# A change to a kernel

A Trainium2 kernel in raw Bass. Each change is traced through the code before it is run; then its result is given, and at the end why.

## The inputs

From the reference program:

~~~python
kernel_name = 'mk_adaln_d1_jaxref_r4_c7d84d'
~~~

The reference program's inputs, by name, type and shape:

~~~text
L0_attn_x: float32 [2, 2048, 256]
L0_attn_Wqkv: float32 [256, 256]
L0_attn_temp: float32 [16, 1]
L0_attn_Wout: float32 [256, 256]
L0_attn_bout: float32 [256]
L0_ffn_g1: float32 [256]
L0_ffn_g2: float32 [256]
L0_ffn_Wq: float32 [256, 256]
L0_ffn_Wkc: float32 [64, 256]
L0_ffn_Wvc: float32 [64, 256]
L0_ffn_Wo: float32 [256, 256]
L0_ffn_Wr: float32 [8, 256]
L0_ffn_expert_bias: float32 [8]
L0_ffn_sW1: float32 [256, 256]
L0_ffn_sW2: float32 [256, 256]
L0_ffn_sW3: float32 [256, 256]
L0_ffn_eW1: float32 [8, 256, 256]
L0_ffn_eW2: float32 [8, 256, 256]
L0_ffn_eW3: float32 [8, 256, 256]
L0_c: float32 [2, 256]
L0_wmod: float32 [256, 1536]
~~~

## The kernel

This version passes the check below. Parts that the changes do not touch are left out, as marked.

~~~python
from contextlib import ExitStack
import concourse.bass as bass
from concourse import mybir
ALU = mybir.AluOpType
ACT = mybir.ActivationFunctionType
F32 = mybir.dt.float32
F32R = mybir.dt.float32r
AX = mybir.AxisListType.X
P = 128
D = 256
NB = 2
NT = 16
S = 2048
NE = 8
EPS_LN = 1e-5
EPS_RMS = 1e-6
POOL_EVERY = 4
NTI = 39
class Prog:
    def __init__(self, nc, ctx):
        self.nc, self.ctx = nc, ctx
        self.q = {k: [] for k in ("pe", "act", "dve", "pool", "sp")}
        self.sem = {k: ctx.enter_context(nc.semaphore("s_" + k)) for k in ("pe", "act", "dve", "pool")}
        self.n = {k: 0 for k in self.sem}
        self.dsem = 0
    def put(self, k, fn, waits):
        self.n[k] += 1
        self.q[k].append((flat(waits), fn, self.sem[k], 1))
        return (self.sem[k], self.n[k])
    def T(self, fn, *w):
        return self.put("pe", fn, w)
    def A(self, fn, *w):
        return self.put("act", fn, w)
    def V(self, fn, *w):
        return self.put("dve", fn, w)
    def G(self, fn, *w):
        return self.put("pool", fn, [w, (self.sem["pool"], self.n["pool"])])
    def counter(self):
        self.dsem += 1
        return [self.ctx.enter_context(self.nc.semaphore(f"d{self.dsem}")), 0]
    def dma(self, k, out, in_, *w, on=None):
        return self.start(k, lambda e: e.dma_start(out, in_), w, on)
    def start(self, k, fn, w, on=None):
        on = on or self.counter()
        on[1] += 1
        self.q[k].append((flat(w), fn, on[0], 16))
        return (on[0], 16 * on[1])
    def do(self, k, fn, *w):
        self.q[k].append((flat(w), fn, None, 0))
    def wait(self, k, *w):
        self.q[k].append((flat(w), None, None, 0))
    def play(self, k, eng):
        seen = {}
        for waits, fn, sem, inc in self.q[k]:
            for s, v in waits:
                if seen.get(s.num, 0) < v:
                    eng.wait_ge(s, v)
                    seen[s.num] = v
            if fn is not None:
                ins = fn(eng)
                if sem is not None:
                    ins.then_inc(sem, inc)
def flat(x):
    out = []
    for y in x:
        if y is None:
            continue
        if isinstance(y, list) or isinstance(y, tuple) and (not y or not isinstance(y[-1], int)):
            out += flat(y)
        else:
            out.append(y)
    return out
def bc(ap, n, axis):
    return ap.unsqueeze(axis).to_broadcast(list(ap.shape[:axis]) + [n] + list(ap.shape[axis:]))
def build(nc, I, out):
    with ExitStack() as ctx:
        _build(nc, ctx, I, out)
def _build(nc, ctx, I, out):
    pr = Prog(nc, ctx)
    T, A, V, G, dma = pr.T, pr.A, pr.V, pr.G, pr.dma
    def sb(name, shape, dt=F32, c=None):
        return (c or ctx).enter_context(nc.sbuf_tensor(name, shape, dt))
    PS = ctx.enter_context(nc.psum_tensor("PS", [P, 8, 512], F32))
    rel = {i: [] for i in range(8)}
    class Ring:
        def __init__(self, banks):
            self.banks, self.i = banks, 0
        def take(self):
            b = self.banks[self.i % len(self.banks)]
            self.i += 1
            return b
# ... lines 92 to 95 left out
    g2c = sb("g2c", [P, 2])
    eps = sb("eps", [P, 2])
    ssq2 = sb("ssq2", [P, NB * NT])
    rs2 = sb("rs2", [P, NB * NT])
    x1d = nc.dram_tensor("x1_scratch", [NB, S, D], F32, kind="Internal").ap()
# ... lines 101 to 123 left out
    xbuf = [nc.dram_tensor(f"xbuf{b}", [NTI * P, D], F32, kind="Internal").ap() for b in range(NB)]
    ybuf = [nc.dram_tensor(f"ybuf{b}", [NTI * P, D], F32, kind="Internal").ap() for b in range(NB)]
# ... lines 126 to 132 left out
    t_g2 = dma("act", g2c[:, :], I["g2"])
    t_e0 = V(lambda e: e.memset(eps[:, 0:1], EPS_LN))
    t_eps = V(lambda e: e.memset(eps[:, 1:2], EPS_RMS))
    for dc in range(2):
        t_wr = V(lambda e, dc=dc: e.tensor_scalar(wr[:, dc, :], wr[:, dc, :], g2c[:, dc:dc + 1], None, ALU.mult), t_wr0, t_g2)
    t_z = G(lambda e: e.memset(zero[:, :], 0.0))
    def tokens(ap, b):
        return ap[b].rearrange("(p t) d -> p t d", t=NT)
    W = []
    with ExitStack() as c:
        nxT = sb("nxT", [P, 2, S], c=c)
        KA0 = sb("KA0", [P, S], F32R, c=c)
        KB0 = sb("KB0", [P, S], F32R, c=c)
    W.append(sb("w0", [P, 2, 2, S]))
    with ExitStack() as c:
        Q01 = [sb(f"Q{i}", [P, S], F32R, c=c) for i in range(4)]
    with ExitStack() as c:
        NX = NG = 4
# ... lines 151 to 158 left out
        y12 = sb("y12", [P, NG, 2, D], c=c)
    W.append(sb("w1", [P, 2, 2, S]))
    wT, w2T = [w[:, 0, :, :] for w in W], [w[:, 1, :, :] for w in W]
    c3 = ExitStack()
    VH = sb("VH", [P, NB * NT, 65], F32R, c=c3)
    VL = sb("VL", [P, NB * NT, 65], F32R, c=c3)
# ... lines 165 to 174 left out
    st = sb("st", [P, 4, 6], c=c1)
    mv = sb("mv", [P, NB * NT, 2], c=c1)
    sd = sb("sd", [P, NB * NT], c=c1)
    rs = sb("rs", [P, NB * NT], c=c1)
    nm = sb("nm", [P, NB * NT], c=c1)
    NXN = 3
# ... lines 181 to 191 left out
    wouts = sb("wouts", [P, 2, NB, D], c=c1)
    mask = sb("mask", [P, 2, 16], c=c1)
    tempB = sb("tempB", [P, 16], c=c1)
    LB = sb("LB", [P, 2, NB, 16], c=c1)
    ssq = sb("ssq", [P, 2, NB, 4], c=c1)
    n2 = sb("n2", [P, 2, NB], c=c1)
    piS = sb("piS", [P, 2, NB, 4], c=c1)
    dS = sb("dS", [P, 2, NB, 4], c=c1)
    cf = sb("cf", [P, 2, NB, 3], c=c1)
    lg = sb("lg", [P, NT, 16], c=c1)
    le = sb("le", [P, NB, NT, 16], c=c1)
    lm = sb("lm", [P, NB, NT, 3], c=c1)
    hT = X2[:, 0:8, :].rearrange("p a d -> p (a d)").rearrange("p (r c n) -> p r c n", r=2, c=2)
    piE = X2[:, NT:NT + 8, :].rearrange("p (r t) d -> p r t d", r=2)
    piT = X2[:, NT + 8:2 * NT, :].rearrange("p a d -> p (a d)").rearrange("p (r c n) -> p r c n", r=2, c=2)
    junk = sb("junk", [P, 512], c=c1)
    wmod = W[1][:, :, :, :].rearrange("p a c n -> p (a c n)")[:, 0:12 * D].rearrange("p (c n) -> p c n", c=2)
    wms = I["wmod"].rearrange("(c p) n -> p c n", p=P)
    t_x = [None] * 8
    def load_x(g):
        b, i = divmod(g, 4)
        t_x[g] = dma("sp", x[:, 4 * g:4 * g + 4, :], tokens(I["x"], b)[:, 4 * i:4 * i + 4, :])
    t_c = dma("sp", cT[:, :, :], I["cT"].rearrange("(c p) b -> p c b", p=P))
    load_x(0)
    t_wm = [dma("sp", wmod[:, :, 0:512], wms[:, :, 0:512])]
    load_x(1)
    t_wq = dma("act", wqkv[:, :, :], I["wqkvT"].rearrange("(c p) n -> p c n", p=P))
    load_x(2)
    t_wm.append(dma("sp", wmod[:, :, 512:1536], wms[:, :, 512:1536]))
    for g in range(3, 8):
        load_x(g)
    t_mk = dma("act", mask[:, :, :], I["mask"].rearrange("(c p) n -> p c n", p=P))
    t_tp = dma("act", tempB[:, :], I["temp"].rearrange("h o -> o h").to_broadcast([P, 16]))
    t_wo = dma("act", wout[:, :, :], I["woutT"].rearrange("(c p) n -> p c n", p=P))
    t_bo = dma("act", boutB[:, :], I["bout"].unsqueeze(0).to_broadcast([P, D]))
    t_wk = dma("act", wk[:, :, :], I["wkcT2"].rearrange("(c p) n -> p c n", p=P))
    t_wv = dma("act", wv[:, :, :], I["wvcT"].rearrange("(c p) n -> p c n", p=P))
    t_wqp = dma("act", wqp[:, :, :], I["wqT"].rearrange("(c p) n -> p c n", p=P))
    t = G(lambda e: e.memset(VH[:, :, 64:65].bitcast(F32), 1.0))
    t_one = G(lambda e: e.memset(VL[:, :, 64:65].bitcast(F32), 0.0), t)
    ring = Ring([0, 1, 2, 3, 4, 5, 6, 7])
    t_modc, t_gab, t_rows, t_mr = [], {}, {0: [], 1: []}, []
    gt_free = [None]
    t_sil = {}
    def silu():
        t = A(lambda e: e.activation(sc[:, :, :], cT[:, :, :], ACT.Exp, scale=-1.0), t_c)
        t = V(lambda e: e.tensor_scalar_add(sc[:, :, :], sc[:, :, :], 1.0), t)
        t = V(lambda e: e.reciprocal(sc[:, :, :], sc[:, :, :]), t)
        t_sil[0] = V(lambda e: e.tensor_tensor(sil[:, :, :], sc[:, :, :], cT[:, :, :], ALU.mult), t)
        t_sil[1] = V(lambda e: e.tensor_copy(silB[:, :, :, :], bc(sil[:, :, :], P, 3)), t_sil[0])
    def mod_cols():
        k = ring.take()
        def f(e):
            for i in range(2):
                for j in range(2):
                    for c in range(2):
                        mm = e.matmul(PS[:, k, (i * 2 + j) * 2:(i * 2 + j) * 2 + 2],
                                      wmod[:, c, i * D + j * P:i * D + j * P + P], sil[:, c, :],
                                      start=(c == 0), stop=(c == 1))
            return mm
        t = T(f, t_wm[0], t_sil[0], rel[k])
        pm = PS[:, k, 0:8].rearrange("p (i j b) -> p i j b", i=2, j=2)
        t_modc.append(V(lambda e: e.tensor_copy(modc[:, 0, :, :], pm[:, 0, :, :]), t))
        t_modc.append(V(lambda e: e.tensor_scalar_add(modc[:, 1, :, :], pm[:, 1, :, :], 1.0), t))
        rel[k] = list(t_modc)
        t_mr.append(t)
    def away(src, dst, t_mr):
        t1 = V(lambda e: e.tensor_scalar(gtmp[:, 0, :], src, 0.0, 2.0, ALU.is_ge, ALU.mult), t_mr, gt_free[0])
        t2 = V(lambda e: e.tensor_scalar(gtmp[:, 1, :], src, -1.0, None, ALU.mult), t_mr, gt_free[0])
        t2 = V(lambda e: e.scalar_tensor_tensor(gtmp[:, 1, :], src, 0.25, gtmp[:, 1, :], ALU.max, ALU.max), t2)
        gt_free[0] = V(lambda e: e.scalar_tensor_tensor(dst, gtmp[:, 0, :], -1.0, gtmp[:, 1, :], ALU.add, ALU.mult), t1, t2)
        return gt_free[0]
    def mod_rows(b, n):
        k = ring.take()
        def f(e):
            for c in range(2):
                mm = e.matmul(PS[:, k, :], silB[:, c, b, :], wmod[:, c, 2 * D + n * 512:2 * D + n * 512 + 512],
                              start=(c == 0), stop=(c == 1))
            return mm
        t = T(f, t_wm, t_sil[1], rel[k])
        t_mr.append(t)
        if n == 0:
            t1 = away(PS[:, k, 0:D], rows[:, b, 0, :], t)
            t2 = V(lambda e: e.tensor_copy(rows[:, b, 1, :], PS[:, k, D:512]), t)
            t_gab[b] = V(lambda e: e.tensor_tensor(gab[:, b, :], rows[:, b, 0, :], boutB[:, :], ALU.mult), t1, t_bo)
        else:
            t1 = V(lambda e: e.tensor_scalar_add(rows[:, b, 2, :], PS[:, k, 0:D], 1.0), t)
            t2 = away(PS[:, k, D:512], gb[:, b, :], t)
        t_rows[b] += [t1, t2]
        rel[k] = [t1, t2]
    t_bn, t_xn, ln_done = {}, {}, [None]
    xn_free = [None] * NXN
    xn_i = [0]
    def stats(key, g, src):
        ts = slice(4 * g, 4 * g + 4)
        for i in range(4):
            ta = V(lambda e, i=i: e.bn_stats(st[:, i, :], x[:, 4 * g + i, :]), src(), ln_done[0])
        for i in range(4):
            tb = V(lambda e, i=i: e.bn_aggr(mv[:, 4 * g + i, :], st[:, i, :]), ta)
        ln_done[0] = tb
        t_bn[key, g] = A(lambda e: e.activation(sd[:, ts], mv[:, ts, 1], ACT.Sqrt, bias=eps[:, 0:1]), tb, t_eps)
    def norm1(g):
        ts = slice(4 * g, 4 * g + 4)
        q = xn_i[0] % NXN
        xn_i[0] += 1
        t1 = V(lambda e: e.reciprocal(rs[:, ts], sd[:, ts]), t_bn[1, g])
        for i in range(4):
            n = 4 * g + i
            t = V(lambda e, i=i, n=n: e.tensor_scalar(xn[:, q, i, :], x[:, n, :], mv[:, n, 0:1], rs[:, n:n + 1],
                                                      ALU.subtract, ALU.mult), t1, xn_free[q])
        t_xn[1, g] = (q, t)
    hT_free = [None, None]
    t_h, t_w = {}, {0: [], 1: []}
    def turn(g):
        b, r = g // 4, g % 2
        q, tx = t_xn[1, g]
        t_h[g] = []
        for dc in range(2):
            k = ring.take()
            def tr(e, dc=dc, k=k):
                for i in range(4):
                    mm = e.transpose(PS[:, k, i * P:i * P + P], xn[:, q, i, dc * P:dc * P + P], ident[:, :])
                return mm
            t = T(tr, tx, t_id, rel[k])
            xn_free[q] = t
            t = A(lambda e, dc=dc, k=k: e.activation(hT[:, r, dc, :], PS[:, k, :], ACT.Identity,
                                                     bias=modc[:, 0, dc, b:b + 1], scale=modc[:, 1, dc, b:b + 1]),
                  t, t_modc, hT_free[r])
            rel[k] = [t]
            t_h[g].append(t)
    def project(g):
        b, r = g // 4, g % 2
        cols = slice(g % 4 * 512, g % 4 * 512 + 512)
        for oc in range(2):
            k = ring.take()
            def f(e, oc=oc, k=k):
                for dc in range(2):
                    mm = e.matmul(PS[:, k, :], wqkv[:, dc, oc * P:oc * P + P], hT[:, r, dc, :], start=(dc == 0), stop=(dc == 1))
                return mm
            tm = T(f, t_h[g], t_wq, rel[k])
            ta = A(lambda e, oc=oc, k=k: e.activation(w2T[b][:, oc, cols], PS[:, k, :], ACT.Square,
                                                      accum_out=ssq[:, oc, b, g % 4:g % 4 + 1]), tm, t_mr if b else None)
            tv = V(lambda e, oc=oc, k=k: e.tensor_copy(wT[b][:, oc, cols], PS[:, k, :]), ta)
            rel[k] = [tv]
            t_w[b].append(tv)
        hT_free[r] = tm
    t_mt, t_lb, t_le, t_pi = [], {}, {}, {}
    t_xp = {}
    lg_free = [None]
    def add_bias(b):
        t_xp[b] = G(lambda e: e.tensor_tensor(x[:, b * NT:b * NT + NT, :], x[:, b * NT:b * NT + NT, :],
                                              bc(gab[:, b, :], NT, 1), ALU.add), t_gab[b], t_w[b], t_x, t_xp.get(b - 1))
    def scales(b):
        if b == 0:
            t_mt.append(V(lambda e: e.tensor_tensor(mask[:, :, :], mask[:, :, :], bc(tempB[:, :], 2, 1), ALU.mult), t_mk, t_tp))
        t = V(lambda e: e.tensor_reduce(n2[:, :, b], ssq[:, :, b, :], AX, ALU.add), t_w[b])
        t = V(lambda e: e.tensor_scalar(n2[:, :, b], n2[:, :, b], 1e-24, None, ALU.max), t)
        t = V(lambda e: e.reciprocal(n2[:, :, b], n2[:, :, b]), t)
        for oc in range(2):
            t_lb[b] = V(lambda e, oc=oc: e.tensor_scalar(LB[:, oc, b, :], mask[:, oc, :], n2[:, oc, b:b + 1], None,
                                                         ALU.mult), t, t_mt)
    def logits(b):
        k = ring.take()
        pl = PS[:, k, 0:256].rearrange("p (t h) -> p t h", h=16)
        def f(e):
            for i in range(NT):
                for oc in range(2):
                    mm = e.matmul(pl[:, i, :], w2T[b][:, oc, i * P:i * P + P], LB[:, oc, b, :],
                                  start=(oc == 0), stop=(oc == 1))
            return mm
        tl = T(f, t_lb[b], rel[k])
        t = V(lambda e: e.tensor_reduce(lm[:, b, :, 0], pl, AX, ALU.max), tl)
        t = V(lambda e: e.tensor_tensor(lg[:, :, :], pl, bc(lm[:, b, :, 0], 16, 2), ALU.subtract), t, lg_free[0])
        rel[k] = [t]
        lg_free[0] = t_le[b] = A(lambda e: e.activation(le[:, b, :, :], lg[:, :, :], ACT.Exp), t)
    def softmax(b):
        t = V(lambda e: e.tensor_reduce(lm[:, b, :, 1], le[:, b, :, :], AX, ALU.add), t_le[b])
        t = V(lambda e: e.reciprocal(lm[:, b, :, 2], lm[:, b, :, 1]), t)
        t_pi[b] = V(lambda e: e.tensor_tensor(le[:, b, :, :], le[:, b, :, :], bc(lm[:, b, :, 2], 16, 2), ALU.mult), t)
    t_pE, t_pT, t_d = {}, {}, {0: [], 1: []}
    pE_free, pT_free = [None, None], [[], []]
    t_junk = [None]
    def spread_pi(b, g):
        r = g % 2
        t_pE[b, g] = A(lambda e: e.activation(
            piE[:, r, :, :].rearrange("p t (h d) -> p (t h) d", d=16),
            bc(le[:, b, 4 * g:4 * g + 4, :].rearrange("p t h -> p (t h)"), 16, 2), ACT.Copy), t_pi[b], pE_free[r])
    def turn_pi(b, g):
        r = g % 2
        t_pT[b, g] = []
        for oc in range(2):
            k = ring.take()
            def tr(e, oc=oc, k=k):
                for i in range(4):
                    mm = e.transpose(PS[:, k, i * P:i * P + P], piE[:, r, i, oc * P:oc * P + P], ident[:, :])
                return mm
            t = T(tr, t_pE[b, g], rel[k])
            pE_free[r] = t
            t = A(lambda e, oc=oc, k=k: e.activation(piT[:, r, oc, :], PS[:, k, :], ACT.Copy,
                                                     accum_out=piS[:, oc, b, g:g + 1]), t, pT_free[r])
            rel[k] = [t]
            t_pT[b, g].append(t)
            t_d[b].append(t)
    def dots(b, g):
        r = g % 2
        cols = slice(g * 512, g * 512 + 512)
        pT_free[r] = []
        for oc in range(2):
            t_junk[0] = V(lambda e, oc=oc: e.tensor_tensor_reduce(
                out=junk[:, :], in0=piT[:, r, oc, :], in1=w2T[b][:, oc, cols], scale=1.0, scalar=0.0,
                op0=ALU.mult, op1=ALU.add, accum_out=dS[:, oc, b, g:g + 1]), t_pT[b, g][oc], t_junk[0])
            t = V(lambda e, oc=oc: e.tensor_tensor(wT[b][:, oc, cols], wT[b][:, oc, cols], piT[:, r, oc, :], ALU.mult),
                  t_pT[b, g][oc], t_w[b])
            pT_free[r] += [t_junk[0], t]
            t_d[b] += [t_junk[0], t]
    t_wg, t_x1, t_o = {}, {}, {}
    def fold(b):
        t1 = V(lambda e: e.tensor_reduce(cf[:, :, b, 0], piS[:, :, b, :], AX, ALU.add), t_d[b])
        t2 = V(lambda e: e.tensor_reduce(cf[:, :, b, 1], dS[:, :, b, :], AX, ALU.add), t_d[b])
        t = V(lambda e: e.tensor_scalar_add(cf[:, :, b, 0], cf[:, :, b, 0], 1e-8), t1)
        t = V(lambda e: e.reciprocal(cf[:, :, b, 0], cf[:, :, b, 0]), t)
        t = V(lambda e: e.tensor_tensor(cf[:, :, b, 1], cf[:, :, b, 1], cf[:, :, b, 0], ALU.mult), t, t2)
        t = V(lambda e: e.tensor_scalar_add(cf[:, :, b, 1], cf[:, :, b, 1], 1.0), t)
        t = V(lambda e: e.reciprocal(cf[:, :, b, 2], cf[:, :, b, 1]), t)
        for oc in range(2):
            t1 = V(lambda e, oc=oc: e.tensor_scalar(wouts[:, oc, b, :], wout[:, oc, :], cf[:, oc, b, 2:3], -1.0,
                                                    ALU.mult, ALU.mult), t, t_wo)
        for oc in range(2):
            t_wg[b] = V(lambda e, oc=oc: e.tensor_tensor(wouts[:, oc, b, :], wouts[:, oc, b, :], rows[:, b, 0, :],
                                                         ALU.mult), t1, t_rows[b])
    def oproj(b, i):
        k = ring.take()
        def f(e):
            for j in range(2):
                n = (2 * i + j) * P
                for oc in range(2):
                    mm = e.matmul(PS[:, k, j * D:j * D + D], wT[b][:, oc, n:n + P], wouts[:, oc, b, :],
                                  start=(oc == 0), stop=(oc == 1))
            return mm
        t = T(f, t_wg[b], t_d[b], rel[k])
        t_o[b] = t
        n = b * NT + 2 * i
        t = V(lambda e: e.tensor_tensor(x[:, n:n + 2, :], PS[:, k, :].rearrange("p (t d) -> p t d", d=D),
                                        x[:, n:n + 2, :], ALU.add), t, t_xp[b])
        rel[k] = [t]
# ... lines 437 to 439 left out
    def norm2(g):
        b = g // 4
        ts = slice(4 * g, 4 * g + 4)
        q = xn_i[0] % NXN
        xn_i[0] += 1
        t = V(lambda e: e.reciprocal(rs[:, ts], sd[:, ts]), t_bn[2, g])
        t = V(lambda e: e.scalar_tensor_tensor(nm[:, ts], mv[:, ts, 0], -1.0, rs[:, ts], ALU.mult, ALU.mult), t)
        for i in range(4):
            n = 4 * g + i
            ta = A(lambda e, i=i, n=n: e.activation(xn[:, q, i, :], x[:, n, :], ACT.Identity, bias=nm[:, n:n + 1],
                                                    scale=rs[:, n:n + 1]), t, xn_free[q])
        t_xn[2, g] = (q, ta)
    def shift2(g):
        b = g // 4
        ts = slice(4 * g, 4 * g + 4)
        q, t = t_xn[2, g]
        t = V(lambda e: e.tensor_tensor(xn[:, q, :, :], xn[:, q, :, :], bc(rows[:, b, 2, :], 4, 1), ALU.mult), t, t_rows[b])
        t_xn[2, g] = (q, G(lambda e: e.tensor_tensor(X2[:, ts, :], xn[:, q, :, :], bc(rows[:, b, 1, :], 4, 1), ALU.add), t,
                           t_rows[b], t_d[1] if b else hT_free))
    def squares(g):
        ts = slice(4 * g, 4 * g + 4)
        q, t = t_xn[2, g]
        for i in range(4):
            n = 4 * g + i
            sq = A(lambda e, i=i, n=n: e.activation(xn[:, q, i, :], X2[:, n, :], ACT.Square, accum_out=ssq2[:, n:n + 1]), t)
        xn_free[q] = sq
        t_sq[g] = A(lambda e: e.activation(rs2[:, ts], ssq2[:, ts], ACT.Sqrt, bias=eps[:, 1:2], scale=1.0 / D), sq)
    def rsqrt2(g):
        ts = slice(4 * g, 4 * g + 4)
        t_h2[g] = V(lambda e: e.reciprocal(rs2[:, ts], rs2[:, ts]), t_sq[g])
    def spill(b):
        t_sp.append(dma("sp", tokens(x1d, b), x[:, b * NT:b * NT + NT, :], [t_x1[8 * b + i] for i in range(8)]))
    QA = [Q01[i][:, :] for i in range(2)]
    QB = [Q01[i][:, :] for i in range(2, 4)]
    KA, KB = [KA0[:, :]], [KB0[:, :]]
# ... lines 475 to 478 left out
    def minus_one(b):
        t_neg[b] = G(lambda e: e.memset(KB[b][64:65, :].bitcast(F32), -1.0), k_free(b))
    def k_free(b):
        return t_o[0] if b == 0 else t_p1
    st_nx = [None, None]
    t_nxT = {}
# ... lines 485 to 489 left out
    def staged(*stages):
        return [lambda i=i, n=n, f=f: f(i - n) for i in range(NT + len(stages) - 1) for n, f in enumerate(stages)
                if 0 <= i - n < NT]
    def nx_jobs(b):
        held = {}
        def scale(i):
            n = b * NT + i
            s = cnt[0] % 2
            cnt[0] += 1
            nxT_free[b] = [t_last_q[0]] if b else [t_o[0]]
            held[i] = s, V(lambda e: e.tensor_scalar(nx[:, s, :], X2[:, n, :], rs2[:, n:n + 1], None, ALU.mult),
                           t_h2[n // 4], st_nx[s])
        def job(i):
            s, t = held[i]
            k = ring.take()
            def tr(e):
                for dc in range(2):
                    mm = e.transpose(PS[:, k, dc * P:dc * P + P], nx[:, s, dc * P:dc * P + P], ident[:, :])
                return mm
            t = T(tr, t, rel[k])
            st_nx[s] = t
            for dc in range(2):
                t2 = A(lambda e, dc=dc: e.activation(nxT[:, dc, i * P:i * P + P], PS[:, k, dc * P:dc * P + P], ACT.Copy,
                                                     scale=g1c[:, dc:dc + 1]), t, t_g1, nxT_free[b])
            rel[k] = [t2]
            t_nxT[b, i] = t2
        return staged(scale, job)
    def k_jobs(b):
        def job(c):
            k = ring.take()
            def mmk(e):
                for dc in range(2):
                    mm = e.matmul(PS[:, k, :], wk[:, dc, :], nxT[:, dc, c * 512:c * 512 + 512], start=(dc == 0), stop=(dc == 1))
                return mm
            t = T(mmk, t_wk, t_nxT[b, 4 * c + 3], rel[k])
            cols = slice(c * 512, c * 512 + 512)
            ta = A(lambda e: e.activation(KA[b][0:64, cols], PS[0:64, k, :], ACT.Copy), t, k_free(b))
            ta = A(lambda e: e.activation(KB[b][0:64, cols], PS[0:64, k, :], ACT.Copy), t)
            th = V(lambda e: e.tensor_copy(ktm[64:128, :].bitcast(F32R), PS[64:128, k, :]), ta, ktm_free[0])
            tv = V(lambda e: e.tensor_tensor(KA[b][64:128, cols], PS[64:128, k, :], ktm[64:128, :], ALU.subtract), th)
            ktm_free[0] = tv
            rel[k] = [tv]
            t_k[b, c] = tv
        return [lambda c=c: job(c) for c in range(4)]
    def v_jobs(b):
        def job(c):
            k = ring.take()
            def mmv(e):
                for i in range(4):
                    for dc in range(2):
                        mm = e.matmul(PS[:, k, i * 64:i * 64 + 64], nxT[:, dc, (4 * c + i) * P:(4 * c + i + 1) * P],
                                      wv[:, dc, :], start=(dc == 0), stop=(dc == 1))
                return mm
# ... lines 543 to 550 left out
    def q_jobs(b, pair):
        def job(c):
            k = ring.take()
            def mmq(e):
                for dc in range(2):
                    mm = e.matmul(PS[:, k, :], wqp[:, dc, pair * P:pair * P + P], nxT[:, dc, c * 512:c * 512 + 512],
                                  start=(dc == 0), stop=(dc == 1))
                return mm
            t = T(mmq, t_wqp, t_nxT[b, 4 * c + 3], rel[k])
            t_last_q[b] = t
            if b == 0 and pair == 0:
                q_free[0] = q_free[1] = t_o[1]
            cols = slice(c * 512, c * 512 + 512)
            for j in range(2):
                s, r = (4 * b + 2 * pair + j) % 3, slice(64 * j, 64 * j + 64)
                ta = A(lambda e, s=s, r=r: e.activation(QA[s][0:64, cols], PS[r, k, :], ACT.Copy), t, q_free[s])
                ta = A(lambda e, s=s, r=r: e.activation(QA[s][64:128, cols], PS[r, k, :], ACT.Copy), t)
                tv = V(lambda e, s=s, r=r: e.tensor_tensor(QB[s][0:64, cols], PS[r, k, :], qaf[s][r, cols], ALU.subtract),
                       ta, q_free[s])
                t_q[b, 2 * pair + j, c] = tv
            rel[k] = [tv]
        return [lambda c=c: job(c) for c in range(4)]
    t_last_q = {}
    MJ = {}
# ... lines 575 to 581 left out
        def job(i, c):
            k = ring.take()
            t = T(lambda e: e.matmul(PS[:, k, :], QA[qs][:, i * P:i * P + P], KA[b][:, c * 512:c * 512 + 512],
                                     start=True, stop=True), t_q[b, h, i // 4], t_k[b, c], rel[k])
            t = V(lambda e: e.tensor_reduce(mx[:, s, i % 8, c:c + 1], PS[:, k, :], AX, ALU.max), t, mx_free[s])
            rel[k] = [t]
            last[:] = [t]
        def rest():
            pass
        def close1():
            mx_free[s] = V(lambda e: e.tensor_reduce(m16[:, s, :], mx[:, s, :, :], AX, ALU.max), last, m_free[s])
        def close2():
            k = ring.take()
            t = T(lambda e: e.transpose(PS[0:8, k, 0:P], m16[:, s, :], ident[:, :]), mx_free[s], rel[k])
            t = V(lambda e: e.tensor_copy(mT[:, s, :], PS[0:8, k, 0:P]), t, m_free[s])
            rel[k] = [t]
            t_m[bh, half] = dma("sp", QB[qs][64:65, half * 1024:half * 1024 + 1024].bitcast(F32),
                                mT[:, s, :].bitcast(F32), t, q_free[qs])
            m_free[s] = t_m[bh, half]
# ... lines 601 to 622 left out
    SB = [(0, 1), (2, 3)]
    pt_free, ph_free, pl_free = [None] * 2, [None] * 3, [None] * 3
    state = {}
    NSTEP = 32
    NMJ = 36
# ... lines 628 to 632 left out
        def f(e):
            for n in range(2):
                q0 = qc * 1024 + n * 512
                e.matmul(PS[:, bk[n], :], KA[b][:, kc * P:kc * P + P], QA[qs][:, q0:q0 + 512], start=True, stop=False)
            for n in range(2):
                q0 = qc * 1024 + n * 512
                mm = e.matmul(PS[:, bk[n], :], KB[b][0:65, kc * P:kc * P + P], QB[qs][0:65, q0:q0 + 512],
                              start=False, stop=True)
            return mm
# ... lines 642 to 647 left out
        rel[bk[0]], rel[bk[1]] = [t], [t]
# ... lines 649 to 652 left out
    def low(put, gs):
        p, r = gs % 2, gs % 3
        t, th = state[gs]
        pt_free[p] = put(lambda e: e.tensor_tensor(PL[:, r, :], PT[:, p, :], phf[:, r, :], ALU.subtract), th, t, pl_free[r], t_p1)
        state[gs] = (th, pt_free[p])
    def av(gs, n):
# ... lines 659 to 662 left out
        r = gs % 3
        c = slice(n * 512, n * 512 + 512)
        def f(e):
            e.matmul(PS[0:65, 4 + n, :], VH[:, b * NT + kc, :], PH[:, r, c], start=(kc == 0), stop=False)
            e.matmul(PS[0:65, 4 + n, :], VL[:, b * NT + kc, :], PH[:, r, c], start=False, stop=False)
            return e.matmul(PS[0:65, 4 + n, :], VH[:, b * NT + kc, :], PL[:, r, c], start=False, stop=(kc == 15))
        t = T(f, th, tl, t_v[b, kc // 4], rel[4 + n] if kc == 0 else None)
        if n == 1:
            ph_free[r] = pl_free[r] = t
# ... lines 672 to 676 left out
    def spread(jobs, a, b):
        return [(a + (b - a) * i / len(jobs), j) for i, j in enumerate(jobs)]
    def main(bh, jobs):
        jobs = sorted(jobs, key=lambda x: x[0])
        for i in range(NSTEP):
            gs = bh * NSTEP + i
# ... lines 683 to 696 left out
    def zero_fill():
        for b in range(NB):
            zv = xbuf[b].rearrange("(n p a) d -> n p a d", p=P, a=3)
            for n in range(NTI // 3):
                t_zf[:] = [dma("sp", zv[n], bc(zero[:, :], 3, 1), t_z, t_p1, on=c_z)]
# ... lines 702 to 708 left out
    def b8(ap):
        return bc(ap, NE, 2)
    def norm_jobs(b):
        def job(i):
            n = b * NT + i
            s = cnt[0] % 2
            cnt[0] += 1
            sqt[0] = A(lambda e: e.activation(nx[:, s, :], X2[:, n, :], ACT.Square, accum_out=ssq2[:, n:n + 1]),
                       t_X2[n], st_nx[s], sqt[0])
            st_nx[s] = sqt[0]
        def close():
            ts = slice(b * NT, b * NT + NT)
            t = A(lambda e: e.activation(rs2[:, ts], ssq2[:, ts], ACT.Sqrt, bias=eps[:, 1:2], scale=1.0 / D), sqt[0],
                  (pr.sem["dve"], pr.n["dve"]))
            t_rs[b] = V(lambda e: e.reciprocal(rs2[:, ts], rs2[:, ts]), t)
        return [lambda i=i: job(i) for i in range(NT)] + [close]
    def rlog_jobs(b):
        held = {}
        def scale(i):
            n = b * NT + i
            s = cnt[0] % 2
            cnt[0] += 1
            held[i] = s, V(lambda e: e.tensor_scalar(nx[:, s, :], X2[:, n, :], rs2[:, n:n + 1], None, ALU.mult), t_rs[b],
                           st_nx[s])
# ... lines 733 to 735 left out
            def tr(e):
                for dc in range(2):
                    mm = e.transpose(PS[:, k, dc * P:dc * P + P], nx[:, s, dc * P:dc * P + P], ident[:, :])
                return mm
# ... lines 740 to 745 left out
        def second(i):
            s, t = held[i]
            k = ring.take()
            def mm(e):
                for dc in range(2):
                    m = e.matmul(PS[:, k, 0:NE], xT[:, s, dc, :], wr[:, dc, :], start=(dc == 0), stop=(dc == 1))
                return m
            t = T(mm, t, t_wr, rel[k])
            xT_free[s] = t
            t_rl[b] = V(lambda e: e.tensor_tensor(r_l[:, i, :], PS[:, k, 0:NE], ebB[:, :], ALU.add), t, t_eb, r_free[0])
            rel[k] = [t_rl[b]]
        return staged(scale, first, second)
    def route_jobs(b):
        held = {}
        return [lambda: choose(b, held), lambda: None, lambda: None, lambda: place(b, held)]
    def choose(b, held):
# ... lines 762 to 767 left out
        for r, (oh, col) in enumerate(((oh1, 2), (oh2, 3))):
# ... lines 769 to 773 left out
            if r == 0:
                t = V(lambda e: e.scalar_tensor_tensor(r_q[:, :, :], oh1[:, :, :], -4.0, r_q[:, :, :], ALU.mult, ALU.add), t)
        tm = V(lambda e: e.tensor_tensor(r_M[:, :, :], oh1[:, :, :].rearrange("p t e -> p e t"),
                                         oh2[:, :, :].rearrange("p t e -> p e t"), ALU.add), t)
        t = V(lambda e: e.tensor_tensor(rm[:, 5, :], rm[:, 3, :], rm[:, 2, :], ALU.subtract), t)
        t = A(lambda e: e.activation(rm[:, 5, :], rm[:, 5, :], ACT.Exp), t)
        t = V(lambda e: e.tensor_scalar_add(rm[:, 6, :], rm[:, 5, :], 1.0), t)
        t = V(lambda e: e.reciprocal(gate[:, b, 0, :], rm[:, 6, :]), t)
        t_gate[b] = V(lambda e: e.tensor_tensor(gate[:, b, 1, :], rm[:, 5, :], gate[:, b, 0, :], ALU.mult), t)
        held["M"] = tm
    def place(b, held):
        k = ring.take()
        def count(e):
            mv_ = r_M[:, :, :].rearrange("p e t -> p (e t)")
            e.matmul(PS[:, k, 0:128], tri[:, 0, :], mv_, start=True, stop=True)
            return e.matmul(PS[:, k, 128:256], tri[:, 1, :], mv_, start=True, stop=True)
        tc = T(count, held["M"], t_tri, rel[k])
        pre = PS[:, k, 0:128].rearrange("p (e t) -> p e t", t=NT)
        tot = PS[:, k, 128:256].rearrange("p (e t) -> p e t", t=NT)
        t = V(lambda e: e.tensor_copy(r_s[:, :, :], tot), tc)
        tn = V(lambda e: e.tensor_reduce(r_e[:, 0, :], r_s[:, :, :], AX, ALU.add), t)
        t1 = V(lambda e: e.memset(r_e[:, 5, :], 1.0), t)
        t1 = V(lambda e: e.memset(r_c[:, :, :], 1.0), t1)
        t1 = V(lambda e: e.tensor_tensor_scan(r_c[:, :, :].rearrange("p e t -> p (e t)"),
                                              r_c[:, :, :].rearrange("p e t -> p (e t)"),
                                              r_s[:, :, :].rearrange("p e t -> p (e t)"), 0.0, ALU.mult, ALU.add), t1)
        t1 = V(lambda e: e.tensor_tensor(r_c[:, :, :], r_c[:, :, :], r_s[:, :, :], ALU.subtract), t1)
        t1 = V(lambda e: e.tensor_tensor(r_c[:, :, :], r_c[:, :, :], pre, ALU.add), t1)
        rel[k] = [t1]
        t = V(lambda e: e.tensor_scalar_add(r_i[:, :], r_e[:, 0, :], 127.0), tn)
        t = V(lambda e: e.tensor_scalar(r_i[:, :], r_i[:, :], 7, 7, ALU.arith_shift_right, ALU.logical_shift_left), t)
        t = V(lambda e: e.tensor_copy(r_e[:, 1, :], r_i[:, :]), t)
        t = V(lambda e: e.tensor_tensor_scan(r_e[:, 2, :], r_e[:, 5, :], r_e[:, 1, :], 0.0, ALU.mult, ALU.add), t, t1)
        te = t
        t = V(lambda e: e.tensor_tensor(r_e[:, 3, :], r_e[:, 1, :], r_e[:, 0, :], ALU.subtract), t)
        t = V(lambda e: e.tensor_tensor_scan(r_e[:, 4, :], r_e[:, 5, :], r_e[:, 3, :], 0.0, ALU.mult, ALU.add), t)
        t = V(lambda e: e.tensor_tensor(r_e[:, 4, :], r_e[:, 4, :], r_e[:, 3, :], ALU.subtract), t)
        t = V(lambda e: e.tensor_tensor(r_c[:, :, :], r_c[:, :, :], bc(r_e[:, 4, :], NT, 2), ALU.add), t, t1)
        for j, oh in enumerate((oh1, oh2)):
            t2 = V(lambda e, oh=oh: e.tensor_tensor(r_M[:, :, :], oh[:, :, :].rearrange("p t e -> p e t"), r_c[:, :, :],
                                                    ALU.mult), t, tc)
            t2 = V(lambda e, j=j: e.tensor_reduce(rm[:, 7, :], r_M[:, :, :].rearrange("p e t -> p t e"), AX, ALU.add), t2)
            t = V(lambda e, j=j: e.tensor_copy(slot[:, b, j, :], rm[:, 7, :]), t2)
        t_slot[b] = t
        t = V(lambda e: e.tensor_tensor(r_t[:, :, :], bc(r_e[0:1, 2, :], NTI, 1), bc(thr[:, :], NE, 2), ALU.is_le), te, t_thr)
        t = V(lambda e: e.tensor_reduce(r_v[:, :], r_t[:, :, :], AX, ALU.add), t)
        t_texp[b] = V(lambda e: e.tensor_scalar(texp[:, b, :], r_v[:, :], float(NE - 1), None, ALU.min), t)
        r_free[0] = t_texp[b]
    t_slot, t_texp = {}, {}
    c_sc = [pr.counter() for _ in range(NB)]
    def scatter_jobs(b):
        def job(i):
            n = b * NT + i
            s = cnt[0] % 2
            cnt[0] += 1
            t = V(lambda e: e.tensor_scalar(nx[:, s, :], X2[:, n, :], rs2[:, n:n + 1], None, ALU.mult), t_rs[b], st_nx[s])
            for j in range(2):
                on = c_nx[s]
                t2 = pr.start("pool", lambda e, j=j: e.indirect_dma_start(
                    out=xbuf[b], out_offset=bass.IndirectOffsetOnAxis(ap=slot[:, b, j, i:i + 1], axis=0),
                    in_=nx[:, s, :], in_offset=None), [t, t_slot[b], t_zf], on)
            st_nx[s] = t2
            t_nxs[n] = t
            t_sc[b] = [(c[0], 16 * c[1]) for c in c_nx]
        return [lambda i=i: job(i) for i in range(NT)]
    t_nxs = {}
    c_nx = [pr.counter(), pr.counter()]
    wst = nxT[:, :, :].rearrange("p c n -> p (c n)")[:, 0:4 * 768].rearrange("p (s c n) -> p s c n", s=2, c=2)
    wsh = KA0[:, 0:2 * 768].rearrange("p (c n) -> p c n", c=2)
    wsl = KB0[:, 0:2 * 768].rearrange("p (c n) -> p c n", c=2)
    wd = I["wexp"].rearrange("e (c p) n -> e p c n", p=P)
    c_w = [pr.counter(), pr.counter()]
    t_raw, t_wsp, f_wst = {}, {}, [[], []]
    order = [NE] + list(range(NE))
    def load_w(ex):
        s = order.index(ex) % 2
        t_raw[ex] = dma("sp", wst[:, s, :, :], wd[ex], f_wst[s], t_last_q[1], on=c_w[s])
    def split_w(ex, hi, lo, free):
        s = order.index(ex) % 2
        t_wsp[ex] = []
        def rows(dc):
            t = t_raw[ex]
            t1 = A(lambda e: e.activation(hi[:, dc, 0:512], wst[:, s, dc, 0:512], ACT.Copy, scale=g2c[:, dc:dc + 1]),
                   t, t_g2, free)
            t_wsp[ex].append(V(lambda e: e.scalar_tensor_tensor(
                lo[:, dc, 0:512], wst[:, s, dc, 0:512], g2c[:, dc:dc + 1], hi[:, dc, 0:512].bitcast(F32),
                ALU.mult, ALU.subtract), t1, free))
        def last():
            t1 = A(lambda e: e.activation(hi[:, :, 512:768], wst[:, s, :, 512:768], ACT.Copy), t_raw[ex], free)
            t_wsp[ex].append(V(lambda e: e.tensor_tensor(lo[:, :, 512:768], wst[:, s, :, 512:768],
                                                         hi[:, :, 512:768].bitcast(F32), ALU.subtract), t1, free))
            f_wst[s] = list(t_wsp[ex])
            nxt = order.index(ex) + 2
            if nxt < len(order):
                load_w(order[nxt])
        return [lambda: rows(0), lambda: rows(1), last]
    def shared_jobs():
        def loads():
            load_w(NE)
            load_w(0)
        return [loads] + [lambda: None] * 4 + split_w(NE, wsh, wsl, t_b0)
    plan = []
    def at(t, f, *args):
        plan.append((t, len(plan), lambda: f(*args)))
    at(0, silu)
    at(8, mod_cols)
    for i in range(4):
        at(20 + 5 * i, mod_rows, i // 2, i % 2)
    for g in range(8):
        at(6 + 5.3 * g, stats, 1, g, lambda g=g: t_x[g])
        at(9 + 5.3 * g, norm1, g)
        at(12 + 5.3 * g, turn, g)
        at(16 + 5.3 * g, project, g)
    for b, t0 in ((0, 37), (1, 58)):
        at(t0, scales, b)
        at(t0 + 1, add_bias, b)
        at(t0 + 2, logits, b)
        at(t0 + 7, softmax, b)
        for g in range(4):
            at(t0 + 9 + 3 * g, spread_pi, b, g)
            at(t0 + 11 + 3 * g, turn_pi, b, g)
            at(t0 + 13 + 3 * g, dots, b, g)
        at(t0 + 23.5, fold, b)
        for i in range(8):
            at(t0 + 25 + 1.8 * i, oproj, b, i)
        at(t0 + 41, spill, b)
        for g in range(4 * b, 4 * b + 4):
            t1 = t0 + 30 + 3.6 * (g % 4)
            at(t1, stats, 2, g, lambda g=g: [t_x1[2 * g], t_x1[2 * g + 1]])
            at(t1 + 3, norm2, g)
            at(t1 + 5, shift2, g)
            at(t1 + 8, squares, g)
            at(t1 + 9.5, rsqrt2, g)
    at(80, minus_one, 0)
    for i, f in enumerate(nx_jobs(0)):
        at(89 + 0.5 * i, f)
    for c in range(4):
        at(94 + 4 * c, k_jobs(0)[c])
        at(95 + 4 * c, v_jobs(0)[c])
        at(102 + 4 * c, q_jobs(0, 0)[c])
    for i, f in enumerate(max_jobs(0, 0)):
        at(116 + 0.6 * i, f)
    for _, _, f in sorted(plan, key=lambda y: y[:2]):
        f()
    t_p1 = t_sp + [t_h2[g] for g in range(8)] + [(pr.sem[k], pr.n[k]) for k in pr.sem]
    c1.close()
    QA2 = sb("QA2", [P, S], F32R, c=c3)
    QB2 = sb("QB2", [P, S], F32R, c=c3)
    KA1 = sb("KA1", [P, S], F32R, c=c3)
    KB1 = sb("KB1", [P, S], F32R, c=c3)
    PT = sb("PT", [P, 2, 1024], c=c3)
    PH = sb("PH", [P, 3, 1024], F32R, c=c3)
    PL = sb("PL", [P, 3, 1024], F32R, c=c3)
    O = sb("O", [65, S], c=c3)
    woa = sb("woa", [65, 4, 257], c=c3)
    QA.append(QA2[:, :])
    QB.append(QB2[:, :])
    KA.append(KA1[:, :])
    KB.append(KB1[:, :])
    qaf.append(QA[2].bitcast(F32))
    phf = PH[:, :, :].bitcast(F32)
    q_free[2] = t_p1
    t_woa = dma("sp", woa[:, :, :], I["woA"], t_p1)
    minus_one(1)
    zero_fill()
    ring = Ring([6, 7])
    NXJ = nx_jobs(1)
    qk(0)
    for bh in range(8):
        b, h = bh // 4, bh % 4
        jobs = spread(max_jobs(0, 1), 0, 40) if bh == 0 else spread(proj_jobs(bh - 1), 4, 46)
        if h % 2:
            nb, npair = (b, 1) if h == 1 else (b + 1, 0)
            if nb < NB:
                jobs += spread(q_jobs(nb, npair), 0, 16)
        if bh == 1:
            jobs += spread([lambda j=j: NXJ[j]() for j in range(2 * NT)], 20, 92)
        if bh == 2:
            jobs += spread([lambda j=j, f=f: f(1)[j]() for f in (k_jobs, v_jobs) for j in range(4)], 0, 80)
        if bh == 4:
            jobs += spread(norm_jobs(0), 48, 92)
        if bh == 5:
            jobs += spread(rlog_jobs(0), 0, 92)
        if bh == 6:
            jobs += spread(shared_jobs(), 70, 92)
        if bh == 6:
            jobs += spread(route_jobs(0), 4, 16) + spread(scatter_jobs(0), 24, 84)
        if bh < 7:
            at = 40 if bh == 0 else 17 if h % 2 else 2
            mid = (at + 92) / 2
            jobs += spread([lambda j=j, bh=bh: MJ[bh + 1, 0][j]() for j in range(NMJ)], at, mid)
            jobs += spread([lambda j=j, bh=bh: MJ[bh + 1, 1][j]() for j in range(NMJ)], mid, 92)
            for hf in range(2):
                MJ[bh + 1, hf] = max_jobs(bh + 1, hf)
        main(bh, jobs)
        if bh == 3:
            t_b0 = (pr.sem["pe"], pr.n["pe"])
    av(8 * NSTEP - 1, 0)
    av(8 * NSTEP - 1, 1)
    t_main = (pr.sem["pe"], pr.n["pe"])
    ring = Ring([6, 7, 0, 1, 2, 3, 4, 5])
    for j in proj_jobs(7):
        j()
    t_p3 = [t_main, t_X2[31], (pr.sem["pe"], pr.n["pe"]), (pr.sem["act"], pr.n["act"]), (pr.sem["dve"], pr.n["dve"])]
    c3.close()
    c4 = ExitStack()
    wh = sb("wh", [P, NE, 2, 768], F32R, c=c4)
    wl = sb("wl", [P, NE, 2, 768], F32R, c=c4)
    xhf = xh[:, :, :, :].bitcast(F32)
    hhf = hh[:, :, :, :].bitcast(F32)
    xo = nxT[:, 1, 1024:2048].rearrange("p (s d) -> p s d", d=D)
    def split_jobs(ex):
        return split_w(ex, wh[:, ex, :, :], wl[:, ex, :, :], t_p3)
    tiles = ([(None, i) for i in range(NT)] + [(0, i) for i in range(NTI)] + [(1, i) for i in range(NTI)]
             + [(None, NT + i) for i in range(NT)])
    NTL = len(tiles)
    tring, hring, yring = Ring([0, 1]), Ring([3, 4]), Ring([5, 6])
    ring = Ring([2, 7])
    c_x = [pr.counter() for _ in range(NX)]
    c_y = [pr.counter() for _ in range(3)]
    f_xg, f_x, f_sg, f_hg, f_h, f_yo = [t_p3] * NX, [t_p3] * 3, [t_p3] * 2, [t_p3] * 2, [t_p3] * 3, [t_p3] * 3
    d_xg, d_x, d_hg, d_h = {}, {}, {}, {}
    t_ys = {}
    t_yo = {0: [], 1: []}
    regs = {}
    def expert(s, e):
        return None if tiles[s][0] is None else regs[s]
    def fetch(s):
        g, i = tiles[s]
        q = s % NX
        if g is None:
            d_xg[s] = V(lambda e: e.tensor_scalar(xg[:, q, :], X2[:, i, :], rs2[:, i:i + 1], None, ALU.mult),
                        t_rs[i // NT], f_xg[q], t_p3)
        else:
            d_xg[s] = dma("sp", xg[:, q, :], xbuf[g][i * P:i * P + P, :], t_sc[g], t_zf, f_xg[q], t_p3, on=c_x[q])
    def split_x(s):
        q, r = s % NX, s % 3
        k = tring.take()
        def tr(e):
            for dc in range(2):
                mm = e.transpose(PS[:, k, dc * P:dc * P + P], xg[:, q, dc * P:dc * P + P], ident[:, :])
            return mm
        t = T(tr, d_xg[s], rel[k])
        f_xg[q] = t
        pv = PS[:, k, 0:256].rearrange("p (c n) -> p c n", c=2)
        ta = A(lambda e: e.activation(xh[:, r, :, :], pv, ACT.Copy), t, f_x[r])
        tv = V(lambda e: e.tensor_tensor(xl[:, r, :, :], pv, xhf[:, r, :, :], ALU.subtract), ta, f_x[r])
        rel[k] = [tv]
        d_x[s] = tv
    def up(s):
        r, q = s % 3, s % 2
# ... lines 1025 to 1027 left out
            def ld(e):
                regs[s] = e.value_load(texp[0:1, g, i:i + 1], min_val=0, max_val=NE - 1)
            pr.do("pe", ld, t_texp[g])
        def f(e):
            ex = expert(s, e)
            n = 0
            for dc in range(2):
                for w, a in ((0, xh), (0, xl), (1, xh)):
                    mm = e.matmul(PS[:, k, :], a[:, r, dc, :], wsel(w, ex, dc, 0, 512), start=(n == 0), stop=(n == 5))
                    n += 1
            return mm
        t = T(f, d_x[s], t_wsp[NE] if g is None else [t_wsp[ex] for ex in range(NE)], rel[k])
        f_x[r] = t
        ta = A(lambda e: e.activation(sg[:, q, :], PS[:, k, 0:256], ACT.Silu), t, f_sg[q])
        tv = V(lambda e: e.tensor_tensor(hg[:, q, :], PS[:, k, 256:512], sg[:, q, :], ALU.mult), ta, f_hg[q])
        f_sg[q] = tv
        rel[k] = [tv]
        d_hg[s] = tv
    def wsel(w, ex, dc, a, b):
        if ex is None:
            return (wsh, wsl)[w][:, dc, a:b]
        return (wh, wl)[w][:, bass.ds(ex, 1), dc, a:b].rearrange("p o n -> p (o n)")
    def split_h(s):
        q, r = s % 2, s % 3
        k = tring.take()
        def tr(e):
            for dc in range(2):
                mm = e.transpose(PS[:, k, dc * P:dc * P + P], hg[:, q, dc * P:dc * P + P], ident[:, :])
            return mm
        t = T(tr, d_hg[s], rel[k])
        f_hg[q] = t
        pv = PS[:, k, 0:256].rearrange("p (c n) -> p c n", c=2)
        ta = A(lambda e: e.activation(hh[:, r, :, :], pv, ACT.Copy), t, f_h[r])
        tv = V(lambda e: e.tensor_tensor(hl[:, r, :, :], pv, hhf[:, r, :, :], ALU.subtract), ta, f_h[r])
        rel[k] = [tv]
        d_h[s] = tv
    def down(s):
        g, i = tiles[s]
        r = s % 3
        k = yring.take()
        def f(e):
            ex = expert(s, e)
            n = 0
            for fc in range(2):
                for a, w in ((hh, 0), (hh, 1), (hl, 0)):
                    mm = e.matmul(PS[:, k, 0:256], a[:, r, fc, :], wsel(w, ex, fc, 512, 768), start=(n == 0), stop=(n == 5))
                    n += 1
            return mm
        t = T(f, d_h[s], rel[k])
        f_h[r] = t
        if g is None:
            t = V(lambda e: e.tensor_tensor(X2[:, i, :], PS[:, k, 0:256], X2[:, i, :], ALU.add), t, t_nxs[i], d_xg[s])
            t_X2[i] = t
        else:
            t = A(lambda e: e.activation(yo[:, r, :], PS[:, k, 0:256], ACT.Copy), t, f_yo[r])
            f_yo[r] = dma("act", ybuf[g][i * P:i * P + P, :], yo[:, r, :], t, on=c_y[r])
            t_yo[g] = [f_yo[x] for x in range(3)]
        rel[k] = [t]
# ... lines 1086 to 1092 left out
    def gather(n):
        b, i, s = n // NT, n % NT, n % NG
        d_xo[n] = dma("sp", xo[:, s, :], tokens(x1d, b)[:, i, :], f_xo[s], t_sp, on=c_xo[s])
        for j in range(2):
            d_g[n] = pr.start("pool", lambda e, j=j: e.indirect_dma_start(
                out=y12[:, s, j, :], out_offset=None, in_=ybuf[b],
                in_offset=bass.IndirectOffsetOnAxis(ap=slot[:, b, j, i:i + 1], axis=0)),
                [t_yo[b], f_g[s], t_slot[b]], c_g[s])
    def finish(n):
        b, i, s = n // NT, n % NT, n % NG
        t = V(lambda e: e.scalar_tensor_tensor(X2[:, n, :], y12[:, s, 0, :], gate[:, b, 0, i:i + 1], X2[:, n, :],
                                               ALU.mult, ALU.add), d_g[n], t_gate[b], t_X2[n])
        t = V(lambda e: e.scalar_tensor_tensor(X2[:, n, :], y12[:, s, 1, :], gate[:, b, 1, i:i + 1], X2[:, n, :],
                                               ALU.mult, ALU.add), t)
        f_g[s] = t
        t = V(lambda e: e.tensor_tensor(X2[:, n, :], X2[:, n, :], gb[:, b, :], ALU.mult), t)
        t = V(lambda e: e.tensor_tensor(X2[:, n, :], X2[:, n, :], xo[:, s, :], ALU.add), t, d_xo[n])
        f_xo[s] = t
        t_fin.append(dma("sp", tokens(out, b)[:, i, :], X2[:, n, :], t, on=c_out))
    def combine_jobs(b):
        def job(i):
            if i < NT:
                gather(b * NT + i)
            if i >= NG - 1:
                finish(b * NT + i - NG + 1)
        return [lambda i=i: job(i) for i in range(NT + NG - 1)]
# ... lines 1119 to 1123 left out
    for s in range(-2, NTL + 2):
        for at, n, make in side:
            if s == at:
                todo.append((n, make()))
        if s == -2:
            for q in range(2):
# ... lines 1130 to 1150 left out
    def _(eng):
        pr.play("sp", eng)
    @block.scalar
    def _(eng):
        pr.play("act", eng)
    @block.vector
    def _(eng):
        pr.play("dve", eng)
    @block.gpsimd
    def _(eng):
        pr.play("pool", eng)
    @block.tensor
    def _(eng):
        pr.play("pe", eng)
def kernel(**inputs):
# ... lines 1166 to 1169 left out
    def tr(w):
        return np.ascontiguousarray(np.swapaxes(w, -1, -2))
# ... lines 1172 to 1193 left out
    I, feeds = {}, {}
    for n, v in arrays.items():
        v = np.ascontiguousarray(v)
        feeds["in_" + n] = v
        I[n] = nc.dram_tensor("in_" + n, v.shape, mybir.dt.from_np(v.dtype), kind="ExternalInput").ap()
    out = nc.dram_tensor("out_0", (NB, S, D), F32, kind="ExternalOutput").ap()
# ... lines 1200 to 1203 left out
~~~

## The check

Each version is built for the chip and then run in the instruction-level simulator with its race detector on. The run must end, and the outputs must be finite and agree with the reference within bounds. A version can fail by a data race, a semaphore race, a deadlock, NaN or inf, wrong values, a read of memory that it has not written, or a refusal by the build. The simulator fills memory that was never written with NaN and refuses most reads of bytes that still belong to an earlier tile.

## Change 1, to the kernel above

~~~diff
--- before.py
+++ after.py
@@ -289,7 +289,10 @@
         for i in range(4):
             tb = V(lambda e, i=i: e.bn_aggr(mv[:, 4 * g + i, :], st[:, i, :]), ta)
         ln_done[0] = tb
-        t_bn[key, g] = A(lambda e: e.activation(sd[:, ts], mv[:, ts, 1], ACT.Sqrt, bias=eps[:, 0:1]), tb, t_eps)
+        t_bn[key, g] = tb
+    def root(key, g):
+        ts = slice(4 * g, 4 * g + 4)
+        t_bn[key, g] = A(lambda e: e.activation(sd[:, ts], mv[:, ts, 1], ACT.Sqrt, bias=eps[:, 0:1]), t_bn[key, g], t_eps)
     def norm1(g):
         ts = slice(4 * g, 4 * g + 4)
         q = xn_i[0] % NXN
@@ -331,9 +334,9 @@
             tm = T(f, t_h[g], t_wq, rel[k])
             ta = A(lambda e, oc=oc, k=k: e.activation(w2T[b][:, oc, cols], PS[:, k, :], ACT.Square,
                                                       accum_out=ssq[:, oc, b, g % 4:g % 4 + 1]), tm, t_mr if b else None)
-            tv = V(lambda e, oc=oc, k=k: e.tensor_copy(wT[b][:, oc, cols], PS[:, k, :]), ta)
-            rel[k] = [tv]
-            t_w[b].append(tv)
+            tv = V(lambda e, oc=oc, k=k: e.tensor_copy(wT[b][:, oc, cols], PS[:, k, :]), tm, t_mr if b else None)
+            rel[k] = [ta, tv]
+            t_w[b] += [ta, tv]
         hT_free[r] = tm
     t_mt, t_lb, t_le, t_pi = [], {}, {}, {}
     t_xp = {}
@@ -878,32 +881,34 @@
     at(0, silu)
     at(8, mod_cols)
     for i in range(4):
-        at(20 + 5 * i, mod_rows, i // 2, i % 2)
+        at(22 + 4.6 * i, mod_rows, i // 2, i % 2)
     for g in range(8):
-        at(6 + 5.3 * g, stats, 1, g, lambda g=g: t_x[g])
-        at(9 + 5.3 * g, norm1, g)
-        at(12 + 5.3 * g, turn, g)
-        at(16 + 5.3 * g, project, g)
-    for b, t0 in ((0, 37), (1, 58)):
+        at(2.8 + 4.6 * g, stats, 1, g, lambda g=g: t_x[g])
+        at(3.4 + 4.6 * g, root, 1, g)
+        at(7.4 + 4.6 * g, norm1, g)
+        at(12.2 + 4.6 * g, turn, g)
+        at(16.9 + 4.6 * g, project, g)
+    for b, t0 in ((0, 35), (1, 54)):
         at(t0, scales, b)
-        at(t0 + 1, add_bias, b)
-        at(t0 + 2, logits, b)
-        at(t0 + 7, softmax, b)
+        at(t0 + 0.5, add_bias, b)
+        at(t0 + 1, logits, b)
+        at(t0 + 6, softmax, b)
         for g in range(4):
-            at(t0 + 9 + 3 * g, spread_pi, b, g)
-            at(t0 + 11 + 3 * g, turn_pi, b, g)
-            at(t0 + 13 + 3 * g, dots, b, g)
-        at(t0 + 23.5, fold, b)
+            at(t0 + 8 + 3 * g, spread_pi, b, g)
+            at(t0 + 10 + 3 * g, turn_pi, b, g)
+            at(t0 + 12 + 3 * g, dots, b, g)
+        at(t0 + 22, fold, b)
         for i in range(8):
-            at(t0 + 25 + 1.8 * i, oproj, b, i)
+            at(t0 + 24 + 1.8 * i, oproj, b, i)
         at(t0 + 41, spill, b)
         for g in range(4 * b, 4 * b + 4):
-            t1 = t0 + 30 + 3.6 * (g % 4)
+            t1 = t0 + 29 + 3.6 * (g % 4)
             at(t1, stats, 2, g, lambda g=g: [t_x1[2 * g], t_x1[2 * g + 1]])
+            at(t1 + 1.8, root, 2, g)
             at(t1 + 3, norm2, g)
-            at(t1 + 5, shift2, g)
-            at(t1 + 8, squares, g)
-            at(t1 + 9.5, rsqrt2, g)
+            at(t1 + 6, shift2, g)
+            at(t1 + 9, squares, g)
+            at(t1 + 11, rsqrt2, g)
     at(80, minus_one, 0)
     for i, f in enumerate(nx_jobs(0)):
         at(89 + 0.5 * i, f)
~~~

### Trace

1. Hunks, in order.
 - `stats` loses its ACT Sqrt. A new `root(key, g)` issues it, reading `mv` and `eps`, writing `sd`, and replacing `t_bn[key, g]`.
 - In `project`, the DVE copy `tv` waits `tm` (plus `t_mr` when b is 1) instead of `ta`. `rel[k]` and `t_w[b]` now hold both tokens. Touched: bank k of `PS`, `wT`, `w2T`, `ssq`.
 - The plan times shift for `mod_rows`, phase one, the two batch chains and phase-two normalisation. `root` gets its own slots.

2. Does `root` always run between `stats` and its reader? Key 1: stats at 2.8+4.6g, root at 3.4+4.6g, norm1 at 7.4+4.6g. For g=0 that is 2.8, 3.4, 7.4; g=4: 21.2, 21.8, 25.8; g=7: 35.0, 35.6, 39.6. Key 2: t1, t1+1.8, t1+3. The argument `t_bn[key, g]` is evaluated when `root` runs and holds the last `bn_aggr` token, so `sd` is written after `mv`. The reciprocal then waits the ACT token. `eps` is covered by `t_eps`. This closes.

3. Can `stats(2,g)` overwrite `mv` while `root(1,g)` reads it? It waits `t_x1`, which follows `t_xp[b]`, which waits `t_w[b]`; that follows turn, norm1 and root. The chain is complete, since every `project` token waits `t_h[g]`.

4. Is `wmod` overwritten too early? It occupies flat floats 0..3071 of `W[1]`. Calls to `mod_rows` fall at 22, 26.6, 31.2 and 35.8, while `project(4)` falls at 35.3. The last call, `mod_rows(1,1)`, is therefore now issued after `project(4)`, whose `t_mr` lacks it.
 Its reads are `wmod[:, c, 1024:1536]`: floats 1024..1535 for c=0 and 2560..3071 for c=1. `project(4)` writes `wT[1][:, oc, 0:512]`: floats 0..511 and 2048..2559. Its `w2T[1]` output starts at 4096. No byte overlaps.
 `project(5)` at 39.9 writes 512..1023 and 2560..3071, and by then `t_mr` has all five tokens. The 2048..2559 piece belongs to the n=0 rows, last read by the call at 31.2, whose token `project(4)` does wait. The inversion is harmless by address.

5. Do the hT and xn slots have their release tokens when reused? turn(g) at 12.2+4.6g needs `hT_free` from project(g-2), at 7.7+4.6g: issued. norm1(g+3) at 21.2+4.6g follows turn(g). norm2(g+3) at t1+13.8 follows squares(g) at t1+9. Across batches, the last squares of batch 0 is at 83.8 and the next use of that slot is later than norm2(4) at 86. Slots hold.

6. Are the batch chains complete at call time? scales(0) at 35 follows project(3) at 30.7; scales(1) at 54 follows project(7) at 49.1. `t_gab[1]` exists from 31.2, before 54.5. dots(b,3) is at t0+21, fold at t0+22, first oproj at t0+24. For batch 0: 56, 57, 59. turn_pi(g+2) at t0+16+3g follows dots(g) at t0+12+3g.
 stats(2, group j) at t0+29+3.6j needs oproj 2j+1 at t0+25.8+3.6j: present. spill at t0+41 follows oproj 7 at t0+36.6.

7. What about overlays in `X2` and the old `W` regions? shift2(0) at 70 follows project(7) and waits `hT_free`. shift2(4) at 89 follows dots(1,3) at 75 and waits all of `t_d[1]`. nx_jobs(0) at 89 follows rsqrt2(3) at 85.8 and oproj(0,7) at 71.6. q_jobs at 102 follows oproj(1,7) at 90.6. rsqrt2(7) at 104.8 precedes construction of `t_p1`. Every wait names a previously issued token, so the static queues form no cycle.

8. Are all readers of the split `project` outputs protected? Formerly `tv` implied `ta`. Now `t_w[b] += [ta, tv]` carries both to the `ssq` reduction, `logits` through `t_lb`, and `add_bias`. `rel[k] = [ta, tv]` makes the next matmul into bank k wait for both readers. Data dependencies are preserved.

9. Are the two readers of bank k ordered with each other? ACT executes `activation(w2T[b][:, oc, cols], PS[:, k, :], ACT.Square, ...)` after `tm`. DVE executes `tensor_copy(wT[b][:, oc, cols], PS[:, k, :])`, also after `tm`. For project(0), oc=0, both waits open on the same PE increment, and both stream all 512 columns of the same bank across all 128 partitions. Nothing separates them: the old `ta` wait is gone and no data flows from one to the other.
 The Trainium skill's PSUM page says that ScalarE and VectorE touching the same bank and quadrant together collide, reads against reads included; the hardware neither arbitrates nor stalls, and readers mostly get wrong data. Taking turns is therefore required. The same pair recurs for oc=1, for g=4 and for g=7.

10. Could queue timing keep them apart? ACT also has turn(g+1), roots and later Square calls; DVE has statistics and norm copies. These loads are not a wait in either direction. In project(0) the next DVE item after the oc=0 copy is the oc=1 copy, and both engines can sit waiting for the same PE count. A 512-column stream on each takes hundreds of nanoseconds, so overlap is likely.
 Some other printed shared-bank code orders its engines: `k_jobs` makes `th` wait `ta`, although it reads other partitions and does not need the values ACT wrote. That does not decide how a checker treats two reads, but the removed edge was the sole protection here.

11. Partly left-out code in `max_jobs`, `v_jobs` and `q_jobs` is not altered and does not decide the finding. No allocation grows.

12. Weighing: the retiming closes everywhere, including the `mod_rows`/`project(4)` inversion, which is safe by addresses. The one fault is the unordered ACT and DVE access to one PSUM bank in every `project` call, first met at g=0. The remaining doubt is whether a pair of reads is reported. The forecast is a PSUM bank conflict, before any numerical comparison.

Verdict before the run: it fails with a data race (chance of passing: 38 in 100).

### Result

The version failed with a data race.

~~~text
PsumBankConflict: PSUM bank conflict (core 0): Activation READ(PS) and the earlier DVE READ(PS) both use PSUM bank 5, partitions 0-31, and nothing orders them: the earlier instruction is DVE instruction #58 and engine Activation is only synchronized with DVE instructions through #44.
Prior Instruction I-3674 : DVE TensorCopy wait:S[s_pe]>=6 out=[dt.float32@w0_set:[[8192, 128], [1, 512]]] in=[dt.float32@PS_set+2560:[[4096, 128], [1, 512]]]  update:S[s_dve]++1
Current Instruction I-478 : ACT Activation wait:S[s_pe]>=6 out=[dt.float32@w0_set+4096:[[8192, 128], [1, 512]], dt.float32@ssq_set:[[16, 128], [1, 1]]] in=[dt.float32@PS_set+2560:[[4096, 128], [1, 512]], 0, 1, 0] func=ActivationFunctionType.Square  update:S[s_act]++1
~~~

## Trying a fix

Step 9 found this fault. DVE instruction #58, the `wT` copy, and the Activation Square with `ssq` both wait `s_pe` >= 6 and read `PS` bank 5; Activation knows DVE only through #44. Restoring the copy's wait on `ta` orders every such pair and keeps the `root` split and retiming.

~~~diff
--- before.py
+++ after.py
@@ -335,5 +335,5 @@
             ta = A(lambda e, oc=oc, k=k: e.activation(w2T[b][:, oc, cols], PS[:, k, :], ACT.Square,
                                                       accum_out=ssq[:, oc, b, g % 4:g % 4 + 1]), tm, t_mr if b else None)
-            tv = V(lambda e, oc=oc, k=k: e.tensor_copy(wT[b][:, oc, cols], PS[:, k, :]), tm, t_mr if b else None)
+            tv = V(lambda e, oc=oc, k=k: e.tensor_copy(wT[b][:, oc, cols], PS[:, k, :]), ta)
             rel[k] = [ta, tv]
             t_w[b] += [ta, tv]
~~~

The copy now starts after the Square on its bank, and through `ta` it also follows `tm` and, for batch 1, `t_mr`. Activation never waits for the copy of the same `oc`, so no cycle arises. Other printed shared-bank readers are already ordered or stay on one engine. The remaining risk is a fault in the new plan times that the conflict hid; the late `mod_rows(1, 1)` reads only columns that `project(4)` does not write, so that risk looks small. Chance of passing: 92 in 100.

The patched version passed the check.

The run passed: the restored wait orders each Square and copy pair in `project`, and the retimed plan with `root` shows no hidden fault; the patched version was not run on a chip. The patch cures the fault. It gives up the overlap of the two readers, which that hunk had allowed. With `tv` behind `ta`, listing `ta` beside `tv` in `rel[k]` and `t_w[b]` is now redundant but harmless. The try's sentence that the other printed shared-bank readers are ordered or stay on one engine is too broad. In `q_jobs` the DVE subtract for j=0 reads partitions 0 to 63 of bank `k`, and the ACT copies for j=1 read partitions 64 to 127 of it, with no wait between them. They touch different quadrants, so they need none, and no other printed place needs the same mend.

## Why change 1 failed

ScalarE and VectorE may not read one PSUM bank and quadrant at the same time. The check's message shows this rule, and the Trainium skill's PSUM page measured such a pair of reads as an error with mostly wrong data. Before the change the copy's wait on `ta` protected these lines. A chip would be harmed whenever the two streams overlap, which is likely here (not run).

The trace in hindsight. The forecast before the first run was right, and step 9 decided it. Step 11 has a slip on which nothing rests: it lists `q_jobs` as partly left out, but its body is printed in full. The recounted times and addresses of step 4 hold, among them `project(4)` at 35.3 before the last `mod_rows` at 35.8. Step 3 rests in part on left-out lines, since the assignment of `t_x1` after `oproj`'s add is not printed. The result settles the doubt of step 12: two unordered reads of one bank and quadrant by ScalarE and VectorE are reported. The patched version keeps the retiming and `root`, and its pass supports steps 2 to 7.

To carry over. When a change frees ScalarE and VectorE to read the same matmul result in parallel, check that one still waits for the other on that PSUM bank and quadrant: two reads conflict too, and passing both tokens to later users does not order the pair.
